# Parallel transformer block: rotary attention plus gated SiLU feed-forward, with residual

A Trainium2 kernel in raw Bass, and a series of changes to it. Each change is traced through the code, then its result is given.

The kernel runs the input in eight chunks of 512 tokens: each is normalised, split into fp16 high and low parts, transposed (by PE for the first chunk, by DMA from the sync queue for the others), projected to queries, keys and values, and passed through a gated feed-forward of `KH` = 6 hidden units. PE writes the eight PSUM banks: `project` uses banks 0 to 3, `gate_up` alternates between two bank pairs named in `GATE_BANKS`, `down` uses banks 4 and up, and `lead` starts the attention maxima early in banks 2 and 3. The scalar engine does normalisation, `silu` and the high parts, the vector engine does rotation, gating, moments and residual adds, and Pool does bias, value copies and the low parts of `qk` and `hid`. Attention then runs over 32 pairs of heads with score maxima, exponentials and an output projection. There is no scheduler, so every cross-engine order is a counting semaphore awaited with `wait_ge`.

## The inputs

The reference program's inputs, by name, type and shape:

~~~text
L0_attn_x: float32 [4, 1024, 256]
L0_attn_Wq: float32 [256, 256]
L0_attn_Wkv: float32 [256, 256]
L0_attn_Wout: float32 [256, 256]
L0_attn_bout: float32 [256]
L0_ffn_w_gate: int32 [768, 256]
L0_ffn_w_up: int32 [768, 256]
L0_ffn_w_down: int32 [256, 768]
~~~

## The kernel

This version passes the check below. Parts that the changes do not touch are left out, as marked.

~~~python
from contextlib import ExitStack
import numpy as np
import concourse.bass as bass
from concourse import mybir
ALU = mybir.AluOpType
ACT = mybir.ActivationFunctionType
AX = mybir.AxisListType
F32 = mybir.dt.float32
BF16 = mybir.dt.bfloat16
FP16 = mybir.dt.float16
I32 = mybir.dt.int32
P = 128
BATCH, SEQ, DIM = 4, 1024, 256
HEADS, DH = 16, 16
HIDDEN = 768
EPS = 1e-5
DEQUANT = 1.0 / 127.0
H_SCALE = 0.25
CHUNK = 512
CT = CHUNK // P
CPB = SEQ // CHUNK
BT = SEQ // P
NCHUNK = BATCH * CPB
KD = DIM // P
KH = HIDDEN // P
HG = HEADS * DH // P
HPG = P // DH
PAIRS = BATCH * HEADS // 2
PPB = HEADS // 2
RING = 4
STEPS = BT
NPART = 2
PROD = 3 * DH
MPARTS = 3
ROWS = PROD + MPARTS
HEAD_ROWS = 64
W_TOP = 4096.0
M_UNIT = (2.0 ** 15, 2.0 ** 5, 1.0)
MAXES = 2 * BT
LEAD = 13
INV_AT = 4
COPY_O_AT = 1
TILE_SLOT = 3
FIRST_SLOT = 2
FIRST = FIRST_SLOT * STEPS + 1
TURNS = PAIRS // RING - 1
LAG = 10
TILES_FROM = (LAG - FIRST_SLOT) // RING
LAST = FIRST_SLOT + TURNS * RING
CREDIT = 2
QH = SEQ // CHUNK
PER_STEP = 2 * QH
PBUF = 4
TILE_INDEX = 2 * (TILE_SLOT + 1)
WHOLE = None
VALUES = {PBUF + n: divmod(n, 2) for n in range(2 * STEPS)}
LAST_VALUES = {n: VALUES[n] for n in range(PBUF, 14)} | {14: (5, WHOLE), 15: (6, WHOLE), 16: (7, WHOLE)}
LOOP_TILES = PAIRS - LAG
BACK_ROWS = P - 2 * DH
LATE_AT = {6: 22, 11: 23}
FRONT_AT = {0: 2, 1: 3, 2: 4, 4: 5, 7: 6, 8: 7, 13: 0, 14: 1}
GATE_BANKS = (6, 0)
LEAD_BANK = 2
LEAD_FROM = CPB
UNITS = KH - 2
def build(nc, x, w_q, w_kv, w_out, b_out, w_gate, w_up, w_down, rope, ident, out):
    xt = x.rearrange("b (t p) d -> b p t d", p=P)
    out_t = out.rearrange("b (t p) d -> b p t d", p=P)
    parts_d = nc.dram_tensor("parts_d", [2, BATCH * HEADS, NPART * DH, SEQ], FP16).ap()
    o_d = nc.dram_tensor("o_d", [BATCH, HG, P, SEQ], F32).ap()
    o_heads = o_d.rearrange("b g (h d) (q n) -> (b g h) d q n", d=DH, q=QH)
    inv_d = nc.dram_tensor("inv_d", [BATCH * HEADS, SEQ], F32).ap()
    inv_groups = inv_d.rearrange("(b g h) n -> b g h n", g=HG, h=HPG)
    with ExitStack() as ctx:
        def sb(name, shape, dt):
            return ctx.enter_context(nc.sbuf_tensor(name, shape, dt))
        def sem(name):
            return ctx.enter_context(nc.semaphore(name))
# ... lines 79 to 109 left out
        def carve(words, dt, pattern=None, room=arena, **dims):
            a = room[:, used[0]:used[0] + words]
            used[0] += words
            if dt != F32:
                a = a.bitcast(dt)
            return a.rearrange(pattern, **dims) if pattern else a
# ... lines 116 to 180 left out
        ps = ctx.enter_context(nc.psum_tensor("ps", [P, 8, CHUNK], F32))
# ... lines 182 to 277 left out
        def bank_proj(t):
            return ps[:, t, :]
        def bank_gate(j):
            return ps[:, GATE_BANKS[j % 2], :]
        def bank_up(j):
            return ps[:, GATE_BANKS[j % 2] + 1, :]
        def bank_x(k):
            return ps[:, 4 + k, :]
        def bank_down(c, t):
            if c < NCHUNK - 1:
                return ps[:, 4 + t // 2, (t % 2) * DIM:(t % 2 + 1) * DIM]
            return ps[:, 4 + t, 0:DIM]
        def lead_units(c):
            n = max(c - LEAD_FROM, 0) * UNITS
            return range(n, n + UNITS if c + 1 < NCHUNK else 2 * LEAD) if c >= LEAD_FROM else range(0)
        def with_tile(p):
            return p >= LAG
        def pair_base(p):
            return PER_STEP * STEPS * p + max(p - LAG, 0)
        def place(p, kt, j):
            n = PER_STEP * kt + j
            return pair_base(p) + n + (n >= TILE_INDEX) * with_tile(p)
        def tile_place(p):
            return pair_base(p) + TILE_INDEX
        def score_bank(n):
            return 4 + n % 3
        @block.sync
        def _(sp):
            def store_chunk(b, s):
                c = b * CPB + s
                sp.wait_ge(qk_turned, 32 * (c + 1))
                for g in range(4):
                    for k in range(NPART):
                        dst = parts_d[g // HG, bass.ds((b * HG + g % HG) * HPG, HPG), k * DH:(k + 1) * DH,
                                      s * CHUNK:(s + 1) * CHUNK]
                        sp.dma_start(dst, parts[:, k, g, :]).then_inc(parts_stored[g], 16)
            def turn_qk(c):
                if c:
                    for g in range(4):
                        sp.wait_ge(parts_stored[g], 16 * NPART * c)
                sp.wait_ge(qk_hi_done, CT * (c + 1))
                sp.dma_start_transpose(parts[:, 0, :, :].rearrange("p g (t n) -> p (g t) n", t=CT),
                                       qk_hi.rearrange("p g t n -> p (g t n)")).then_inc(qk_turned, 16)
                sp.wait_ge(qk_lo_done, CT * (c + 1))
                sp.dma_start_transpose(parts[:, 1, :, :].rearrange("p g (t n) -> p (g t) n", t=CT),
                                       qk_lo.rearrange("p g t n -> p (g t n)")).then_inc(qk_turned, 16)
            def turn_x(c):
                if c >= 2:
                    sp.wait_ge(up_done, KH * (c - 1))
                sp.wait_ge(x_hi_done, c)
                sp.dma_start_transpose(xh[c % 2].rearrange("p k (t n) -> p (k t) n", t=CT),
                                       x_hi.rearrange("p k t n -> p (k t n)")).then_inc(x_turned, 16)
                sp.wait_ge(x_lo_done, c)
                sp.dma_start_transpose(xl[c % 2].rearrange("p k (t n) -> p (k t) n", t=CT),
                                       x_lo.rearrange("p k t n -> p (k t n)")).then_inc(x_turned, 16)
            def load_pair(p, ring):
                if p % PPB == 0:
                    for g in range(4):
                        sp.wait_ge(parts_stored[g], 16 * NPART * CPB * (p // PPB + 1))
                for a in range(2):
# ... lines 338 to 340 left out
                    for tile, first, part in ((qs, 0, q[0:DH, :]), (qs, DH, q), (ks, 0, k), (ks, 2 * DH, k[0:DH, :])):
                        n = part.shape[0]
                        sp.dma_start(tile[ring][top + first:top + first + n, :], part).then_inc(stacks_in[ring], 16)
            def turn_rows(p, slot):
                sp.wait_ge(msplit_done, p + 1)
                if p >= 2:
                    sp.wait_ge(m_in[(slot - 2) % RING], 32 * ((p - 2) // RING + 1))
                sp.dma_start_transpose(mrows[slot % 2][:, :, :], mparts[slot % 2][:, :]).then_inc(mturned, 16)
            def load_mrows(p, slot):
                sp.wait_ge(mturned, 16 * (p + 1))
                n = MPARTS * BT
                for a in range(2):
                    top = HEAD_ROWS * a + PROD
                    sp.dma_start(qs[slot % RING][top:top + MPARTS, :], mrows[slot % 2][a * n:(a + 1) * n, 0, :]
                                 ).then_inc(m_in[slot % RING], 16)
# ... lines 356 to 363 left out
            def store_inv(p, slot):
                sp.wait_ge(inv_done, p + 1)
                for half in range(QH):
                    tok = slice(half * CHUNK, (half + 1) * CHUNK)
                    sp.dma_start(inv_d[bass.ds(2 * p, 2), tok], invs[slot % 2][half * HEAD_ROWS:(half + 1) * HEAD_ROWS, :]
                                 ).then_inc(inv_stored[slot % 2], 16)
# ... lines 370 to 377 left out
            def store_res(b, t, n, k):
                if isinstance(n, int) and n >= LOOP_TILES:
                    sp.wait_ge(late_done, n - LOOP_TILES + 1)
                else:
                    sp.wait_ge(res_done, n + 1)
                sp.dma_start(out_t[bass.ds(b, 1), :, bass.ds(t, 1), :].rearrange("o p t d -> p (o t d)"),
                             res[k]).then_inc(res_free[k], 16)
            def load_x(c):
                sp.dma_start(x_all[:, c * CT:(c + 1) * CT, :],
                             xt[c // CPB][:, c % CPB * CT:(c % CPB + 1) * CT, :]).then_inc(x_in[c], 16)
# ... lines 388 to 397 left out
            sp.dma_start(int_d, w_down.rearrange("(k p) n -> p k n", p=P)).then_inc(ints_in[2], 16)
            for c in range(3, NCHUNK):
                load_x(c)
            for g in range(HG):
                sp.dma_start(wo[:, g, :], w_out[g * P:(g + 1) * P, :]).then_inc(wo_in[g], 16)
            sp.wait_ge(wlast_set, 1)
            for j in range(PER_STEP):
                head = HEADS - 2 + j % 2
                sp.dma_start(wlast[32 * j:32 * j + DH, :], w_out[head * DH:(head + 1) * DH, :]).then_inc(wlast_in, 16)
            sp.wait_ge(units_set, MPARTS)
            for i in range(RING):
                for a in range(2):
                    top = HEAD_ROWS * a + PROD
                    sp.dma_start(ks[i][top:top + MPARTS, :], unit_rows[:, :]).then_inc(units_in, 16)
            for c in range(NCHUNK):
                if c + 1 < NCHUNK:
                    turn_x(c + 1)
                else:
                    turn_rows(0, 0)
                    load_mrows(0, 0)
                turn_qk(c)
                store_chunk(c // CPB, c % CPB)
                if c + 1 == CPB:
                    for p in range(2):
                        load_pair(p, p)
            def load_last(g, landed):
                rows = P if g == 0 else BACK_ROWS
                for k in range(CPB):
                    tok = slice(k * CHUNK, (k + 1) * CHUNK)
                    sp.dma_start(olast[k][0:rows, g, :], o_d[BATCH - 1, g, 0:rows, tok]).then_inc(landed, 16)
# ... lines 428 to 430 left out
            def tile_of(n):
                return n // BT, n % BT, n, n % 2
            def load_next(p):
                n = p + 1 - LAG
                for q in (p - 3, p - 2):
                    sp.wait_ge(inv_stored[q % 2], 16 * QH * (q // 2 + 1))
                sp.wait_ge(divided, CREDIT + n - 1)
                load_tile(*tile_of(n)[0:2], n % 2)
# ... lines 439 to 484 left out
        def _(pe):
            def turn_first_x():
                pe.wait_ge(xn_ready, 1)
                for k in range(KD):
                    for t in range(CT):
                        mm = pe.transpose(bank_x(k)[:, t * P:(t + 1) * P], xn[:, t, k * P:(k + 1) * P], identf[:, :])
                        if k + t == 0:
                            mm.then_inc(wout_done, CREDIT)
                    mm.then_inc(xT_ready, 1)
            def project(c):
                if c:
                    pe.wait_ge(x_turned, 32 * c)
                else:
                    pe.wait_ge(xT_copied, 2 * KD)
                if c == 1:
                    pe.wait_ge(whi_done, 2)
                    pe.wait_ge(wlo_done, 2)
                for t in range(CT):
                    if c and t == 0:
                        pe.wait_ge(silu_done, KH * c)
                        pe.wait_ge(hid_done, KH * c)
                    if t == 2 and c > LEAD_FROM:
                        pe.wait_ge(max_done, UNITS * (c - LEAD_FROM))
                    tok = slice(t * P, (t + 1) * P)
                    for k in range(KD):
                        if c == 0:
                            mm = pe.matmul(bank_proj(t), xnT[:, k, tok], wqkv[:, k, :],
                                           start=(k == 0), stop=(k == KD - 1))
                        else:
                            hi, lo = xh[c % 2][:, k, tok], xl[c % 2][:, k, tok]
                            pe.matmul(bank_proj(t), hi, wqkv_hi[:, k, :], start=(k == 0), stop=False)
                            pe.matmul(bank_proj(t), hi, wqkv_lo[:, k, :], start=False, stop=False)
                            mm = pe.matmul(bank_proj(t), lo, wqkv_hi[:, k, :], start=False, stop=(k == KD - 1))
                    mm.then_inc(proj_done, 1)
            def gate_up(c, j):
                if c + j == 0:
                    pe.wait_ge(xl_ready, KD)
                    pe.wait_ge(wg_ready, 1)
                    pe.wait_ge(wud_ready, 1)
                elif j == 1:
                    pe.wait_ge(rope_read, CT * c + 2)
                elif j:
                    pe.wait_ge(silu_done, KH * c + j - 1)
                    pe.wait_ge(hid_done, KH * c + j - 1)
                for w, bank, done in ((wg, bank_gate(j), gate_done), (wu, bank_up(j), up_done)):
                    n = 0
                    for k in range(KD):
                        for xp in (xh[c % 2], xl[c % 2]):
                            mm = pe.matmul(bank, w[:, k, j * P:(j + 1) * P], xp[:, k, :],
                                           start=(n == 0), stop=(n == 2 * KD - 1))
                            n += 1
                    mm.then_inc(done, 1)
            def down(c, t):
                if t == 0:
                    pe.wait_ge(wud_ready, 2)
                    pe.wait_ge(hh_done, KH * (c + 1))
                    pe.wait_ge(hl_done, KH * (c + 1))
                    if c:
                        pe.wait_ge(y_done, CT * c)
                for n in range(2 * KH):
                    hp = (hh, hl)[n // KH]
                    mm = pe.matmul(bank_down(c, t), hp[:, n % KH, t * P:(t + 1) * P], wd[:, n % KH, :],
                                   start=(n == 0), stop=(n == 2 * KH - 1))
                mm.then_inc(down_done, 1)
            def down_most(c, t):
                if t == 0:
                    pe.wait_ge(hh_done, KH * (c + 1) - 1)
                    pe.wait_ge(hl_done, KH * (c + 1) - 1)
                    pe.wait_ge(y_done, CT * c)
                elif t == 2:
                    pe.wait_ge(silu_done, KH * c + 5)
                    pe.wait_ge(hid_done, KH * c + 5)
                for n in range(2 * (KH - 1)):
                    hp = (hh, hl)[n // (KH - 1)]
                    k = n % (KH - 1)
                    pe.matmul(bank_down(c, t), hp[:, k, t * P:(t + 1) * P], wd[:, k, :], start=(n == 0), stop=False)
            def down_rest(c, t):
                if t == 0:
                    pe.wait_ge(hh_done, KH * (c + 1))
                    pe.wait_ge(hl_done, KH * (c + 1))
                pe.matmul(bank_down(c, t), hh[:, KH - 1, t * P:(t + 1) * P], wd[:, KH - 1, :], start=False, stop=False)
                pe.matmul(bank_down(c, t), hl[:, KH - 1, t * P:(t + 1) * P], wd[:, KH - 1, :], start=False, stop=True
                          ).then_inc(down_done, 1)
            def lead(n):
                pl, kt, h = n // MAXES, n % MAXES // 2, n % 2
                if n % MAXES == 0:
                    pe.wait_ge(stacks_in[pl], 16 * 8)
                pe.wait_ge(max_done, n)
                for a in range(2):
                    top = HEAD_ROWS * a
                    mm = pe.matmul(ps[:, LEAD_BANK + a, :], qs[pl][top:top + PROD, kt * P:(kt + 1) * P],
                                   ks[pl][top:top + PROD, h * CHUNK:(h + 1) * CHUNK], start=True, stop=True)
                mm.then_inc(max_scores, 1)
# ... lines 578 to 582 left out
            pe.matmul(ps[:, 7, 0:2], onesf[:, :], wmax[:, :], start=True, stop=True).then_inc(wsum_done, 1)
            for c in range(NCHUNK):
                project(c)
                if c == 0:
                    pe.wait_ge(wsum_done, 2)
                else:
                    for t in range(CT):
                        down(c - 1, t)
                gate_up(c, 0)
                gate_up(c, 1)
                units = lead_units(c)
                for j in range(2, KH):
                    if units:
                        if j == 2:
                            pe.wait_ge(rope_read, CT * (c + 1))
                        lead(units[j - 2])
                    gate_up(c, j)
                for n in units[UNITS:]:
                    lead(n)
            def free(p, first, last):
                exps = 0
                for n in range(max(first, 0), last + 1):
                    q = p - (n < pair_base(p))
                    if with_tile(q) and n == tile_place(q):
                        pe.wait_ge(wout_copied, q - LAG + 1)
                    else:
                        k = n - pair_base(q)
                        k -= with_tile(q) and k > TILE_INDEX
                        exps = PER_STEP * STEPS * q + k + 1
                if exps:
                    pe.wait_ge(exp_done, exps)
            def scores(turn, ls, half):
                p = turn * RING + ls // STEPS
                ring = (ls // STEPS) % RING
                kt = ls % STEPS
                if isinstance(turn, int) and turn + ls == 0:
                    pe.wait_ge(y_done, CT * (NCHUNK - 1) + 2 + half)
                if kt == 0 and half == 0:
                    pe.wait_ge(m_in[ring], 32 * (turn + ls // (RING * STEPS) + 1))
                free(p, place(p, kt, 2 * half) - 3, place(p, kt, 2 * half + 1) - 3)
# ... lines 623 to 644 left out
            def maxima(turn, m, h):
                pl, kt = m // STEPS, m % STEPS
                p, ring, k = turn * RING + pl, pl % RING, 2 * kt + h
                n = MAXES * p + k
                if k == 0:
                    pe.wait_ge(stacks_in[ring], 16 * 8 * (turn + pl // RING + 1))
                if not isinstance(n, int) or n >= 2:
                    pe.wait_ge(max_done, n - 1)
                for a in range(2):
                    top = HEAD_ROWS * a
                    mm = pe.matmul(ps[:, 2 * h + a, :], qs[ring][top:top + PROD, kt * P:(kt + 1) * P],
                                   ks[ring][top:top + PROD, h * CHUNK:(h + 1) * CHUNK], start=True, stop=True)
                mm.then_inc(max_scores, 1)
# ... lines 658 to 671 left out
            def last_out(t):
                return ps[:, t // 2, (t % 2) * DIM:(t % 2 + 1) * DIM]
            def project_front(t):
                if t == 0:
                    pe.wait_ge(late_done, (BATCH - 1) * BT - LOOP_TILES)
                pe.matmul(last_out(t), olast[t // CT][:, 0, t % CT * P:(t % CT + 1) * P], wo[:, 0, :],
                          start=(t % 2 == 0), stop=False)
            def project_back(t):
                pe.matmul(last_out(t), olast[t // CT][0:BACK_ROWS, 1, t % CT * P:(t % CT + 1) * P], wo[0:BACK_ROWS, 1, :],
                          start=False, stop=False)
            def step(turn, ls, last_turn=False):
# ... lines 683 to 686 left out
                for half in range(2):
# ... lines 688 to 697 left out
                    elif p == 0 and slot:
                        if slot == 1:
                            pe.wait_ge(identh_ready, 1)
                            pe.wait_ge(y_done, CT * NCHUNK)
                        for k in range(KD):
                            pe.matmul(ps[:, 7, :], identh[:, :], wg[:, k, 0:CHUNK], start=True, stop=True)
# ... lines 704 to 761 left out
                               start=False, stop=(t % 2 == 1))
                if t % 2:
                    mm.then_inc(last_done, 1)
        @block.scalar
        def _(act):
            def roots(a, b):
                act.wait_ge(var_done, b + 1)
                act.activation(std[:, a:b], mv[:, a:b, 1], ACT.Sqrt, bias=epsb[:, 0:1]).then_inc(std_done, 1)
            def normalise(c):
                act.wait_ge(shift_done, 1 if c == 0 else 2 if c == 1 else 3 if c < 5 else 4)
                if c == 1:
                    act.wait_ge(xT_ready, KD)
                elif c:
                    act.wait_ge(x_lo_done, c - 1)
                for t in range(CT):
                    n = c * CT + t
                    ins = act.activation(xn[:, t, :], x_all[:, n, :], ACT.Identity, scale=rstd[:, n:n + 1],
                                         bias=shift[:, n:n + 1])
                ins.then_inc(xn_ready, 1)
            def copy_first_x(k):
                act.wait_ge(xT_ready, k + 1)
                act.activation(xnT[:, k, :], bank_x(k), ACT.Copy).then_inc(xT_copied, 1)
                act.activation(xh[0][:, k, :], bank_x(k), ACT.Copy).then_inc(xT_copied, 1)
            def high_x(c):
                if c == 1:
                    act.wait_ge(wg_ready, 1)
                else:
                    act.wait_ge(x_turned, 32 * (c - 1))
                act.wait_ge(xn_ready, c + 1)
                act.activation(x_hi.rearrange("p k t n -> p t k n"), xn.rearrange("p t (k n) -> p t k n", k=KD), ACT.Copy
                               ).then_inc(x_hi_done, 1)
            def high_w():
                act.wait_ge(proj_done, CT)
# ... lines 795 to 800 left out
            def second_scale():
                act.wait_ge(rope_read, CT)
                for o in range(2):
                    table = rope_sb[:, :, :, o, :]
                    act.activation(table, table, ACT.Copy, scale=wunit[:, o:o + 1]).then_inc(rope_scaled, 1)
            def silu(c, j):
                act.wait_ge(gate_done, KH * c + j + 1)
                act.wait_ge(hid_done, KH * c + max(j - 1, 0))
                act.activation(gact[j % 2][:, :], bank_gate(j), ACT.Silu, scale=DEQUANT).then_inc(silu_done, 1)
            def high(c, j):
                if j == 0:
                    act.wait_ge(down_done, CT * c)
                act.wait_ge(hid_done, KH * c + j + 1)
                act.activation(hh[:, j, :], hid[j % 3][:, :], ACT.Copy).then_inc(hh_done, 1)
            def high_qk(c):
                if c:
                    act.wait_ge(qk_turned, 32 * c)
                for t in range(CT):
                    act.wait_ge(rope_done, CT * c + t + 1)
                    act.activation(qk_hi[:, :, t, :], qk[:, t, :].rearrange("p (g n) -> p g n", g=4), ACT.Copy
                                   ).then_inc(qk_hi_done, 1)
# ... lines 822 to 828 left out
            for c in range(NCHUNK):
# ... lines 830 to 842 left out
                if c == 0:
                    high_w()
                for j in range(3, KH):
                    silu(c, j)
                    high(c, j - 1)
                if c == 0:
                    second_scale()
                high(c, KH - 1)
                if c < 2:
                    roots(2 * CT + 3 * CT * c, 2 * CT + 3 * CT * (c + 1))
            for g in range(HG):
                act.wait_ge(wo_in[g], 16)
            act.wait_ge(root_done, 1)
            act.activation(wo[:, :, :], wo[:, :, :], ACT.Copy, scale=scale[:, 0:1]).then_inc(wo_scaled, 1)
            act.wait_ge(wlast_in, 16 * PER_STEP)
            act.activation(wlast[:, :], wlast[:, :], ACT.Copy, scale=scale[:, 0:1]).then_inc(wo_scaled, 1)
            act.activation(warm[:, :], epsb[:, :], ACT.Exp)
            act.wait_ge(qk_turned, 32 * NCHUNK)
            def exps(turn, ls):
                pl = ls // STEPS
# ... lines 863 to 865 left out
                for j in range(PER_STEP):
                    if j == 0 and s >= PBUF:
                        act.wait_ge(pv_done, s - PBUF + 1)
                    if j % 2 == 0:
# ... lines 870 to 876 left out
            def copy_o(p, slot, turn):
                act.wait_ge(pv_done, STEPS * (p + 1))
                if p >= 2:
                    act.wait_ge(o_stored[slot % 2], 16 * (PER_STEP + 1) * (turn * (RING // 2) + slot // 2))
                act.activation(osb[slot % 2], ps[:, 7, :], ACT.Copy).then_inc(o_copied, 1)
            def copy_tile(n, k, bank):
                act.wait_ge(wout_done, CREDIT + n + 1)
                if n == 0:
                    act.wait_ge(wo_gain_done, 1)
                if n >= 2:
                    act.wait_ge(res_free[k], 16 * ((n - k) // 2))
                act.activation(res[k], ps[:, bank, 0:DIM], ACT.Copy, scale=wo_unit[:, 0:1]).then_inc(wout_copied, 1)
# ... lines 889 to 897 left out
        def _(dve):
            dve.memset(epsb[:, :], EPS).then_inc(var_done, 1)
            def moments(first, n):
                for t in range(first, first + n):
                    if t % CT == 0:
                        dve.wait_ge(x_in[t // CT], 16)
                    dve.bn_stats(stats[:, t, :], x_all[:, t, :]).then_inc(stats_done, 1)
                    if t > first:
                        dve.wait_ge(stats_done, t)
                        dve.bn_aggr(mv[:, t - 1, :], stats[:, t - 1, :]).then_inc(var_done, 1)
                dve.wait_ge(stats_done, t + 1)
                dve.bn_aggr(mv[:, t, :], stats[:, t, :]).then_inc(var_done, 1)
            def inverse(k, a, b):
                dve.wait_ge(std_done, k + 1)
                dve.reciprocal(rstd[:, a:b], std[:, a:b]).then_inc(rstd_done, 1)
                dve.wait_ge(rstd_done, k + 1)
                dve.scalar_tensor_tensor(shift[:, a:b], mv[:, a:b, 0], -1.0, rstd[:, a:b], ALU.mult, ALU.mult
                                         ).then_inc(shift_done, 1)
            def rotate(c, t):
                dve.wait_ge(proj_done, CT * c + t + 1)
                dve.wait_ge(rope_scaled, 2 if c == 0 else 4)
                src = bank_proj(t).rearrange("p (o h d) -> p o h d", o=2, d=DH)
                a = rope_a[t % 2].rearrange("p (o h d) -> p o h d", o=2, d=DH)
# ... lines 921 to 927 left out
                dve.tensor_tensor(b[:, :, :, half:DH], src[:, :, :, 0:half], sin[:, :, :, half:DH], ALU.mult
                                  ).then_inc(rope_read, 1)
            def rotated(c, t):
                if t == 0:
                    dve.wait_ge(qk_hi_done, CT * c)
                    dve.wait_ge(qk_lo_done, CT * c)
                    dve.wait_ge(v_kept, c)
                dve.wait_ge(rope_read, CT * c + t + 1)
                dve.tensor_tensor(qk[:, t, :], rope_a[t % 2], rope_b[t % 2], ALU.add).then_inc(rope_done, 1)
            def low_first_x(k):
                dve.wait_ge(xT_copied, 2 * (k + 1))
                dve.tensor_tensor(xl[0][:, k, :], xnT[:, k, :], xh[0][:, k, :], ALU.subtract).then_inc(xl_ready, 1)
            def low_x(c):
                if c == 1:
                    dve.wait_ge(wud_ready, 1)
                else:
                    dve.wait_ge(x_turned, 32 * (c - 1))
                dve.wait_ge(x_hi_done, c)
                dve.tensor_tensor(x_lo.rearrange("p k t n -> p t k n"), xn.rearrange("p t (k n) -> p t k n", k=KD),
                                  x_hi.rearrange("p k t n -> p t k n"), ALU.subtract).then_inc(x_lo_done, 1)
            def low_w(o):
                if o == 0:
                    dve.wait_ge(proj_done, CT)
                    dve.wait_ge(xl_ready, KD)
                    dve.wait_ge(wgain_done, 1)
                part = slice(o * DIM, (o + 1) * DIM)
                dve.wait_ge(whi_done, o + 1)
                dve.scalar_tensor_tensor(wqkv_lo[:, :, part], wqkv[:, :, part], wgain[:, o:o + 1],
                                         wqkv_hi[:, :, part], ALU.mult, ALU.subtract).then_inc(wlo_done, 1)
            def gated(c, j):
                dve.wait_ge(silu_done, KH * c + j + 1)
                dve.wait_ge(up_done, KH * c + j + 1)
                dve.wait_ge(hh_done, KH * c + max(j - 2, 0))
                dve.wait_ge(hl_done, KH * c + max(j - 2, 0))
                dve.scalar_tensor_tensor(hid[j % 3][:, :], bank_up(j), DEQUANT * H_SCALE, gact[j % 2][:, :],
                                         ALU.mult, ALU.mult).then_inc(hid_done, 1)
            def add_ffn(c, t):
                dve.wait_ge(down_done, CT * c + (t // 2 * 2 + 2 if c < NCHUNK - 1 else t + 1))
                if t == 0:
                    dve.wait_ge(biased, CT * (c + 1))
                row = x_all[:, c * CT + t, :]
                dve.scalar_tensor_tensor(row, bank_down(c, t), DEQUANT / H_SCALE, row, ALU.mult, ALU.add
                                         ).then_inc(y_done, 1)
            def rope_chunk(c):
                for t in range(CT):
                    rotate(c, t)
                    if t >= 1:
                        rotated(c, t - 1)
                    if c in (1, 2) and t == 1:
                        inverse(c + 1, 2 * CT + 3 * CT * (c - 1), 2 * CT + 3 * CT * c)
                rotated(c, CT - 1)
            def balance():
                for o in range(2):
                    dve.tensor_reduce(wmax[:, o:o + 1], wqkv[:, :, o * DIM:(o + 1) * DIM], AX.XY, ALU.max,
                                      apply_absolute_value=True).then_inc(wmax_done, 1)
                dve.wait_ge(wsum_done, 1)
                dve.tensor_scalar(wsum[:, :], ps[:, 7, 0:2], 1e-30, None, ALU.max).then_inc(wsum_done, 1)
                dve.wait_ge(wsum_done, 2)
                dve.reciprocal(ratio[:, 0:1], wsum[:, 0:1]).then_inc(wsum_done, 1)
                dve.wait_ge(wsum_done, 3)
                dve.tensor_tensor(ratio[:, 1:2], ratio[:, 0:1], wsum[:, 1:2], ALU.mult).then_inc(ratio_done, 1)
            def scale_rope(by):
                for o in range(2):
                    table = rope_sb[:, :, :, o, :]
                    dve.tensor_scalar(table, table, by[:, o:o + 1], None, ALU.mult).then_inc(rope_scaled, 1)
# ... lines 993 to 1001 left out
            def maxima(turn, m, h, bank):
                pl, kt = m // STEPS, m % STEPS
                k = 2 * kt + h
                p = turn * RING + pl
                n = MAXES * p + k
                dve.wait_ge(max_scores, n + 1)
                dve.tensor_reduce(negmax[pl % 2][:, h, :, kt], ps[:, bank:bank + 2, :],
                                  AX.X, ALU.max, negate=True).then_inc(max_done, 1)
                if k + 1 == MAXES:
                    combine(p, pl)
            def combine(p, pl):
                if not (isinstance(p, int) and p < 2):
                    dve.wait_ge(msplit_done, p - 1)
                dve.wait_ge(max_done, MAXES * (p + 1))
                dve.tensor_tensor(rowmax[pl % 2][:, :, :], negmax[pl % 2][:, 0, :, :], negmax[pl % 2][:, 1, :, :],
                                  ALU.min).then_inc(rowmax_done, 1)
            moments(0, CT)
            inverse(0, 0, CT)
            moments(CT, CT)
            inverse(1, CT, 2 * CT)
            dve.wait_ge(ident_in, 16)
            dve.tensor_copy(identh[:, :], identf[:, :]).then_inc(identh_ready, 1)
            dve.wait_ge(wqkv_in, 32)
            balance()
            first_scale()
            for k in range(KD):
                low_first_x(k)
            dve.wait_ge(ints_in[0], 16)
            dve.tensor_copy(wg[:, :, :], int_g).then_inc(wg_ready, 1)
            for c in range(NCHUNK):
                rope_chunk(c)
                if c:
                    for t in range(CT):
                        add_ffn(c - 1, t)
                gated(c, 0)
                gated(c, 1)
                units = lead_units(c)
                for j in range(2, KH):
                    if c + 1 < NCHUNK and j == 2:
                        low_x(c + 1)
                    if units:
                        n = units[j - 2]
                        maxima(0, n // 2, n % 2, LEAD_BANK)
                    if c == 1:
                        moments(2 * CT + 3 * (CT + j - 2), 3)
                    gated(c, j)
                    if c == 0 and j in (3, 4):
                        low_w(j - 3)
                if c == 0:
                    moments(2 * CT, 3 * CT)
                for n in units[UNITS:]:
                    maxima(0, n // 2, n % 2, LEAD_BANK)
            for t in range(CT):
                add_ffn(NCHUNK - 1, t)
            dve.wait_ge(wo_scaled, 1)
            dve.tensor_reduce(wo_max[:, 0:1], wo[:, :, :], AX.XY, ALU.max, apply_absolute_value=True
                              ).then_inc(wo_max_done, 1)
            def wo_range():
                dve.wait_ge(wo_sum, 1)
                dve.tensor_scalar(wo_unit[:, 0:1], ps[:, 7, 0:1], 1e-30, 1.0 / W_TOP, ALU.max, ALU.mult
                                  ).then_inc(wo_sum, 1)
            def wo_gain():
                dve.wait_ge(wo_sum, 2)
                dve.reciprocal(wo_unit[:, 1:2], wo_unit[:, 0:1]).then_inc(wo_gain_done, 1)
            def invert(p, slot):
                dve.wait_ge(o_stored[slot % 2], 16 * (PER_STEP + 1) * pairs_before(p, slot))
                if not isinstance(p, int) or p >= 2:
                    dve.wait_ge(inv_stored[slot % 2], 16 * QH * (pairs_before(p, slot) - 1))
                dve.reciprocal(invs[slot % 2], sums[slot % 2]).then_inc(inv_done, 1)
            def pairs_before(p, slot):
                return (p - slot % 2) // 2 + 1
# ... lines 1073 to 1091 left out
            def divide_last(g, landed, done):
                rows = P if g == 0 else BACK_ROWS
                dve.wait_ge(landed, 16 * 2 * CPB)
                for k in range(CPB):
                    dve.tensor_tensor(olast[k][0:rows, g, :], olast[k][0:rows, g, :], ilast[k][0:rows, g, :], ALU.mult
                                      ).then_inc(done, 1)
            def add_late(n):
                dve.wait_ge(wout_done, CREDIT + n + 1)
                dve.wait_ge(res_free[n % 2], 16 * (n // 2))
                dve.tensor_tensor(res[n % 2], ps[:, 0, 0:DIM], x_all[:, n, :], ALU.add).then_inc(late_done, 1)
# ... lines 1102 to 1115 left out
        def _(pool):
# ... lines 1117 to 1124 left out
            for i in range(2):
                ins = pool.memset(mparts[i][:, :], 0.0)
            ins.then_inc(divided, CREDIT)
            pool.wait_ge(divided, CREDIT)
            for w, of, i in ((wu, int_u, 1), (wd, int_d, 2)):
                pool.wait_ge(ints_in[i], 16)
                pool.tensor_copy(w[:, :, :], of).then_inc(wud_ready, 1)
            pool.wait_ge(bias_in, 16)
            def low_hid(c, j):
                pool.wait_ge(hh_done, KH * c + j + 1)
                if j == 0:
                    pool.wait_ge(down_done, CT * c)
                pool.tensor_tensor(hl[:, j, :], hid[j % 3][:, :], hh[:, j, :], ALU.subtract).then_inc(hl_done, 1)
            def low_qk(c, t):
                if c == 0 and t == 0:
                    pool.wait_ge(wud_ready, 2)
                elif t == 0:
                    pool.wait_ge(qk_turned, 32 * c)
                pool.wait_ge(qk_hi_done, CT * c + t + 1)
                pool.tensor_tensor(qk_lo[:, :, t, :], qk[:, t, :].rearrange("p (g n) -> p g n", g=4), qk_hi[:, :, t, :],
                                   ALU.subtract).then_inc(qk_lo_done, 1)
            def keep_values(c):
                pool.wait_ge(rope_done, CT * (c + 1))
                pool.tensor_copy(v_all[:, c * CT:(c + 1) * CT, :], qk[:, :, DIM:2 * DIM]).then_inc(v_kept, 1)
            def add_bias(c):
                pool.wait_ge(xn_ready, c + 1)
                for t in range(CT):
                    row = x_all[:, c * CT + t, :]
                    pool.tensor_tensor(row, row, bias[:, :], ALU.add).then_inc(biased, 1)
            def split_max(p, slot):
                pool.wait_ge(rowmax_done, p + 1)
                if not (isinstance(p, int) and p < 2):
                    pool.wait_ge(mturned, 16 * (p - 1))
                rm = rowmax[slot % 2][:, :, :]
# ... lines 1159 to 1163 left out
                pool.wait_ge(msplit, n + 2)
                pool.tensor_tensor(mrest[:, :, :], rm, mwhole[:, :, :], ALU.subtract).then_inc(msplit, 1)
                pool.wait_ge(msplit, n + 3)
                pool.tensor_tensor(mp[:, :, 1, :], mrest[:, :, :], munit[:, 2, :, :], ALU.mult).then_inc(msplit, 1)
                pool.wait_ge(msplit, n + 4)
                pool.tensor_tensor(mwhole[:, :, :], mp[:, :, 1, :], munit[:, 3, :, :], ALU.mult).then_inc(msplit, 1)
                pool.wait_ge(msplit, n + 5)
                pool.tensor_tensor(mp[:, :, 2, :], mrest[:, :, :], mwhole[:, :, :], ALU.subtract).then_inc(msplit_done, 1)
            for c in range(NCHUNK):
                add_bias(c)
                if c + 1 == NCHUNK:
                    split_max(0, 0)
                if c:
                    for t in range(CT):
                        low_qk(c, t)
                keep_values(c)
                for j in range(KH):
                    low_hid(c, j)
                    if c == 0 and 1 <= j <= CT:
                        low_qk(0, j - 1)
            def stage_values(p, batch, slot, pair):
                for a in range(2):
                    src = v_all[:, bass.ds(batch * BT, BT), bass.ds(pair * 2 * DH + a * DH, DH)]
                    ins = pool.tensor_copy(vstage[slot % 2][:, a, :, 0:DH], src)
                ins.then_inc(v_staged, 1)
            pool.wait_ge(y_done, CT * NCHUNK)
            for i in range(2):
                for a in range(2):
                    pool.memset(vstage[i][:, a, :, DH:2 * DH], 1.0).then_inc(ones_set, 1)
            pool.wait_ge(ones_set, 5)
            stage_values(0, 0, 0, 0)
            def divide(n, k):
# ... lines 1196 to 1198 left out
                if n >= LOOP_TILES:
                    div.then_inc(divided, 1)
                    return
                div.then_inc(quotient, 1)
                pool.wait_ge(quotient, 2 * n + 1)
                pool.tensor_copy(atile_hi[k], atile[k]).then_inc(quotient, 1)
                pool.wait_ge(quotient, 2 * n + 2)
                pool.tensor_tensor(atile_lo[k], atile[k], atile_hi[k], ALU.subtract).then_inc(divided, 1)
            def split_wo():
                pool.wait_ge(wo_gain_done, 1)
# ... lines 1209 to 1212 left out
                pool.wait_ge(wo_split, 2)
                pool.tensor_tensor(wo_lo[:, :, :], whole, wo_hi[:, :, :], ALU.subtract).then_inc(wo_split, 1)
            def add_tile(n, k, row):
                pool.wait_ge(wout_copied, n + 1)
                pool.tensor_tensor(res[k], res[k], x_all[:, bass.ds(row, 1), :].rearrange("p o d -> p (o d)"), ALU.add
                                   ).then_inc(res_done, 1)
# ... lines 1219 to 1256 left out
def kernel(L0_attn_x, L0_attn_Wq, L0_attn_Wkv, L0_attn_Wout, L0_attn_bout,
# ... lines 1258 to 1274 left out
    for name, a in laid_out.items():
        a = np.ascontiguousarray(a)
        arrays[f"{name}_dram"] = a
        args.append(nc.dram_tensor(f"{name}_dram", a.shape, mybir.dt.from_np(a.dtype), kind="ExternalInput").ap())
    args.append(nc.dram_tensor("out_dram", (BATCH, SEQ, DIM), F32, kind="ExternalOutput").ap())
# ... lines 1280 to 1283 left out
~~~

## The check

Each version is built for the chip and then run in the instruction-level simulator with its race detector on. The run must end, and the outputs must be finite and agree with the reference within bounds. A version can fail by a data race (a PSUM bank conflict among them), a semaphore race, a deadlock, NaN or inf, wrong values, a read of memory that it has not written, or a refusal by the build. The simulator fills memory that was never written with NaN and refuses most reads of bytes that still belong to an earlier tile.

## Change 1, to the kernel above

~~~diff
--- before.py
+++ after.py
@@ -59,7 +59,7 @@
 BACK_ROWS = P - 2 * DH
 LATE_AT = {6: 22, 11: 23}
 FRONT_AT = {0: 2, 1: 3, 2: 4, 4: 5, 7: 6, 8: 7, 13: 0, 14: 1}
-GATE_BANKS = (6, 0)
+GATE_BANKS = (0, 6)
 LEAD_BANK = 2
 LEAD_FROM = CPB
 UNITS = KH - 2
@@ -501,8 +501,8 @@
                     pe.wait_ge(wlo_done, 2)
                 for t in range(CT):
                     if c and t == 0:
-                        pe.wait_ge(silu_done, KH * c)
-                        pe.wait_ge(hid_done, KH * c)
+                        pe.wait_ge(silu_done, KH * c - 1)
+                        pe.wait_ge(hid_done, KH * c - 1)
                     if t == 2 and c > LEAD_FROM:
                         pe.wait_ge(max_done, UNITS * (c - LEAD_FROM))
                     tok = slice(t * P, (t + 1) * P)
@@ -521,9 +521,12 @@
                     pe.wait_ge(xl_ready, KD)
                     pe.wait_ge(wg_ready, 1)
                     pe.wait_ge(wud_ready, 1)
+                if j == 0:
+                    pe.wait_ge(rope_read, CT * c + 2)
                 elif j == 1:
-                    pe.wait_ge(rope_read, CT * c + 2)
-                elif j:
+                    pe.wait_ge(silu_done, KH * c)
+                    pe.wait_ge(hid_done, KH * c)
+                else:
                     pe.wait_ge(silu_done, KH * c + j - 1)
                     pe.wait_ge(hid_done, KH * c + j - 1)
                 for w, bank, done in ((wg, bank_gate(j), gate_done), (wu, bank_up(j), up_done)):
@@ -552,8 +555,8 @@
                     pe.wait_ge(hl_done, KH * (c + 1) - 1)
                     pe.wait_ge(y_done, CT * c)
                 elif t == 2:
-                    pe.wait_ge(silu_done, KH * c + 5)
-                    pe.wait_ge(hid_done, KH * c + 5)
+                    pe.wait_ge(silu_done, KH * (c + 1))
+                    pe.wait_ge(hid_done, KH * (c + 1))
                 for n in range(2 * (KH - 1)):
                     hp = (hh, hl)[n // (KH - 1)]
                     k = n % (KH - 1)
@@ -937,14 +940,6 @@
             def low_first_x(k):
                 dve.wait_ge(xT_copied, 2 * (k + 1))
                 dve.tensor_tensor(xl[0][:, k, :], xnT[:, k, :], xh[0][:, k, :], ALU.subtract).then_inc(xl_ready, 1)
-            def low_x(c):
-                if c == 1:
-                    dve.wait_ge(wud_ready, 1)
-                else:
-                    dve.wait_ge(x_turned, 32 * (c - 1))
-                dve.wait_ge(x_hi_done, c)
-                dve.tensor_tensor(x_lo.rearrange("p k t n -> p t k n"), xn.rearrange("p t (k n) -> p t k n", k=KD),
-                                  x_hi.rearrange("p k t n -> p t k n"), ALU.subtract).then_inc(x_lo_done, 1)
             def low_w(o):
                 if o == 0:
                     dve.wait_ge(proj_done, CT)
@@ -1034,17 +1029,17 @@
                     for t in range(CT):
                         add_ffn(c - 1, t)
                 gated(c, 0)
+                if c == 1:
+                    moments(5 * CT, 2)
                 gated(c, 1)
                 units = lead_units(c)
                 for j in range(2, KH):
-                    if c + 1 < NCHUNK and j == 2:
-                        low_x(c + 1)
                     if units:
                         n = units[j - 2]
                         maxima(0, n // 2, n % 2, LEAD_BANK)
+                    gated(c, j)
                     if c == 1:
-                        moments(2 * CT + 3 * (CT + j - 2), 3)
-                    gated(c, j)
+                        moments(5 * CT + 2 * (j - 1), 4 if j + 1 == KH else 2)
                     if c == 0 and j in (3, 4):
                         low_w(j - 3)
                 if c == 0:
@@ -1143,6 +1138,13 @@
                 pool.wait_ge(qk_hi_done, CT * c + t + 1)
                 pool.tensor_tensor(qk_lo[:, :, t, :], qk[:, t, :].rearrange("p (g n) -> p g n", g=4), qk_hi[:, :, t, :],
                                    ALU.subtract).then_inc(qk_lo_done, 1)
+            def low_x(c):
+                if c >= 2:
+                    pool.wait_ge(x_turned, 32 * (c - 1))
+                pool.wait_ge(x_hi_done, c)
+                for k in range(KD):
+                    ins = pool.tensor_tensor(x_lo[:, k, :, :], xn[:, :, k * P:(k + 1) * P], x_hi[:, k, :, :], ALU.subtract)
+                ins.then_inc(x_lo_done, 1)
             def keep_values(c):
                 pool.wait_ge(rope_done, CT * (c + 1))
                 pool.tensor_copy(v_all[:, c * CT:(c + 1) * CT, :], qk[:, :, DIM:2 * DIM]).then_inc(v_kept, 1)
@@ -1177,6 +1179,8 @@
                     for t in range(CT):
                         low_qk(c, t)
                 keep_values(c)
+                if c + 1 < NCHUNK:
+                    low_x(c + 1)
                 for j in range(KH):
                     low_hid(c, j)
                     if c == 0 and 1 <= j <= CT:
~~~

The change swaps `GATE_BANKS`, adjusts the waits in `project`, `gate_up` and `down_most` to match, moves `low_x` from the vector engine to Pool, and regroups `moments` in the second chunk. Two things are to be checked: whether every earlier access to the bytes of `x_lo` has finished before `low_x(1)` writes them, and whether each PSUM bank's last reader has finished before `project` or `gate_up` overwrites it.

`for w, of, i in ((wu, int_u, 1), (wd, int_d, 2)):` makes Pool copy `int_u` and then `int_d`, each copy adding one to `wud_ready`. The deleted vector `low_x` held its first write behind `dve.wait_ge(wud_ready, 1)`, so `x_lo` takes arena bytes that the `int_u` copy reads. Pool's `low_x` at `c == 1` waits only for `x_hi_done` at 1. That count follows `wg_ready` and `xn_ready`, and Pool's earlier waits on `bias_in`, `xn_ready` and `rope_done` rest on loads, `normalise` and `project(0)`. None contains `wud_ready`.

The banks hold. Unit 4 is last in banks 0 and 1 and brings both counts to `KH * c - 1`; `gate_up(c, 0)` waits for two `rotate` reads, and `gate_up(c, 1)` for unit 5.

The write of `x_lo` therefore has no order against the completed read of `int_u`, which is a data race. By the Trainium skill's "GPSIMD Engine Reference", each core finishes its share of an instruction before its next one on the same partitions, so on a chip the overlap may be harmless; the check's rule is what breaks.

Verdict: it fails with a data race.

Result: the version failed with a data race.

~~~text
RaceCondition: Single-core race (core 0)
WRITE(arena) without proper synchronization with prior op READ(arena) which is Pool instruction #16, but this WRITE is only synchronized with Pool instructions through #15.
Prior Instruction I-12557 :  PL TensorCopy wait:S[ints_in1]>=16 out=[dt.float16@side_set+1536:[[17408, 128], [1, 1536]]] in=[dt.int32@arena_set+1536:[[15360, 128], [1, 1536]]]  update:S[wud_ready]++1
Current Instruction I-12569 :  PL TensorTensor wait:S[x_hi_done]>=1 out=[dt.float16@arena_set+5120:[[30720, 128], [1, 512]]] in=[dt.float32@arena_set+4608:[[15360, 128], [256, 4], [1, 128]], dt.float16@arena_set+2048:[[30720, 128], [1, 512]]] op=AluOpType.subtract 
~~~

## Change 2, to the kernel above

~~~diff
--- before.py
+++ after.py
@@ -521,9 +521,12 @@
                     pe.wait_ge(xl_ready, KD)
                     pe.wait_ge(wg_ready, 1)
                     pe.wait_ge(wud_ready, 1)
+                if j == 0:
+                    pe.wait_ge(rope_read, CT * c + 2)
                 elif j == 1:
-                    pe.wait_ge(rope_read, CT * c + 2)
-                elif j:
+                    pe.wait_ge(silu_done, KH * c)
+                    pe.wait_ge(hid_done, KH * c)
+                else:
                     pe.wait_ge(silu_done, KH * c + j - 1)
                     pe.wait_ge(hid_done, KH * c + j - 1)
                 for w, bank, done in ((wg, bank_gate(j), gate_done), (wu, bank_up(j), up_done)):
@@ -552,8 +555,8 @@
                     pe.wait_ge(hl_done, KH * (c + 1) - 1)
                     pe.wait_ge(y_done, CT * c)
                 elif t == 2:
-                    pe.wait_ge(silu_done, KH * c + 5)
-                    pe.wait_ge(hid_done, KH * c + 5)
+                    pe.wait_ge(silu_done, KH * (c + 1))
+                    pe.wait_ge(hid_done, KH * (c + 1))
                 for n in range(2 * (KH - 1)):
                     hp = (hh, hl)[n // (KH - 1)]
                     k = n % (KH - 1)
~~~

The change makes `gate_up` wait on `rope_read` at `j == 0`, on the previous chunk's `silu_done` and `hid_done` at `j == 1`, and raises the `t == 2` waits in `down_most`. Two things are to be checked: whether banks 0 and 1 are free of `rotate` reads before `gate_up(c, 1)` writes them, and whether every raised count can be reached without depending on the waiting instruction.

`GATE_BANKS = (6, 0)` puts even units in banks 6 and 7 and odd units in banks 0 and 1. `rotate(c, 0)` reads bank 0 and `rotate(c, 1)` reads bank 1, each adding one to `rope_read`. PE now waits for `CT * c + 2` ahead of `gate_up(c, 0)`, and PE meets its waits in program order, so that count also stands ahead of `gate_up(c, 1)`. Unit 5 of the previous chunk was covered when `project(c)` waited for `KH * c`. Both banks are free.

The `rope_read` count needs `project(c)`, already issued, and `rope_scaled`. For chunk 0, `first_scale()` precedes the `wg` copy that `gate_up(0, 0)` awaits anyway; later chunks use `second_scale` of chunk 0. `gated(c, 0)` comes after all four rotates. The `j == 1` counts repeat those of `project(c)` and are 0 in chunk 0.

In `down_most`, 47 becomes 48. `silu(7, 5)` and `gated(7, 5)` use `gate_up(7, 5)` from the chunk loop, and `gated(7, 5)` asks for `hh_done` and `hl_done` at 45, so no `down` of chunk 7 is needed.

Verdict: it passes the check.

Result: the version passed the check.

## Change 3, to the kernel above

~~~diff
--- before.py
+++ after.py
@@ -501,8 +501,8 @@
                     pe.wait_ge(wlo_done, 2)
                 for t in range(CT):
                     if c and t == 0:
-                        pe.wait_ge(silu_done, KH * c)
-                        pe.wait_ge(hid_done, KH * c)
+                        pe.wait_ge(silu_done, KH * c - 1)
+                        pe.wait_ge(hid_done, KH * c - 1)
                     if t == 2 and c > LEAD_FROM:
                         pe.wait_ge(max_done, UNITS * (c - LEAD_FROM))
                     tok = slice(t * P, (t + 1) * P)
~~~

The change lowers by one the `silu_done` and `hid_done` counts that `project` waits for before the first matmul of each chunk after the first. Two things are to be checked: whether `gate_up(c, 0)` finds banks 6 and 7 fully read, and whether the lowered counts cover the last reads of banks 0 and 1 by `silu` and `gated` before `project` writes there.

`GATE_BANKS = (6, 0)` places units 0, 2 and 4 in banks 6 and 7. Unit 4 of chunk c - 1 is the fifth of six, and its `silu` and `gated` bring both counts to `KH * c - 1`, which `project(c)` awaits. `down(c - 1, t)` writes only banks 4 and 5 there, so `gate_up(c, 0)` finds its banks read.

Unit 5 puts its gate product in bank 0 and its up product in bank 1, and its readers are the sixth. At `c == 1` PE waits for `silu_done` and `hid_done` at 5, then `project(1)` writes bank 0. `silu(0, 5)` needs `gate_done` at 6 and `hid_done` at 4, so it can be reading bank 0 at that moment. `x_turned` rests on chunk 1's splits, `whi_done` on `high_w` before `silu(0, 3)`, and `wlo_done` on `low_w` after `gated(0, 4)`; none covers it.

`gated(0, 5)` on bank 1 is equally uncovered, but `t` = 0 writes first. The Trainium skill's "PSUM — Partial Sum Buffer" says such a meeting is not arbitrated and can corrupt the read.

Verdict: it fails with a data race.

Result: the version failed with a data race.

~~~text
PsumBankConflict: PSUM bank conflict (core 0): PE WRITE(ps) and the earlier Activation READ(ps) both use PSUM bank 0, partitions 0-31, and nothing orders them: the earlier instruction is Activation instruction #32 and engine PE is only synchronized with Activation instructions through #30. Two engines may not access one 2048-byte PSUM bank within the same 32-partition quadrant at the same time, reads included and whether or not their bytes overlap (here partitions 0-127 on Activation and 0-127 on PE): the bank is one single-ported RAM per partition and the hardware does not arbitrate. On trn2 the NEFF runs to completion and NRT reports TRAINIUM_NC_ERROR_TYPE_PSUM_COLLISION (NRT_EXEC_COMPLETED_WITH_ERR, code 1004), a colliding read can return corrupted data and a colliding Activation or DVE write is mostly dropped; measured for every pairing of a PE write, an Activation read or write and a DVE read or write in one block, clean across quadrants and across banks. Order the two with a semaphore wait, or put them on different banks. (neuron-cc's scheduler fences such pairs, in a pass concourse does not run; Tile serializes the accesses to each PSUM bank.)
[cut]
~~~

## Change 4, on top of change 2

~~~diff
--- before.py
+++ after.py
@@ -59,7 +59,7 @@
 BACK_ROWS = P - 2 * DH
 LATE_AT = {6: 22, 11: 23}
 FRONT_AT = {0: 2, 1: 3, 2: 4, 4: 5, 7: 6, 8: 7, 13: 0, 14: 1}
-GATE_BANKS = (6, 0)
+GATE_BANKS = (0, 6)
 LEAD_BANK = 2
 LEAD_FROM = CPB
 UNITS = KH - 2
@@ -501,8 +501,8 @@
                     pe.wait_ge(wlo_done, 2)
                 for t in range(CT):
                     if c and t == 0:
-                        pe.wait_ge(silu_done, KH * c)
-                        pe.wait_ge(hid_done, KH * c)
+                        pe.wait_ge(silu_done, KH * c - 1)
+                        pe.wait_ge(hid_done, KH * c - 1)
                     if t == 2 and c > LEAD_FROM:
                         pe.wait_ge(max_done, UNITS * (c - LEAD_FROM))
                     tok = slice(t * P, (t + 1) * P)
@@ -1037,17 +1037,17 @@
                     for t in range(CT):
                         add_ffn(c - 1, t)
                 gated(c, 0)
+                if c == 1:
+                    moments(5 * CT, 2)
                 gated(c, 1)
                 units = lead_units(c)
                 for j in range(2, KH):
-                    if c + 1 < NCHUNK and j == 2:
-                        low_x(c + 1)
                     if units:
                         n = units[j - 2]
                         maxima(0, n // 2, n % 2, LEAD_BANK)
+                    gated(c, j)
                     if c == 1:
-                        moments(2 * CT + 3 * (CT + j - 2), 3)
-                    gated(c, j)
+                        moments(5 * CT + 2 * (j - 1), 4 if j + 1 == KH else 2)
                     if c == 0 and j in (3, 4):
                         low_w(j - 3)
                 if c == 0:
@@ -1146,6 +1146,15 @@
                 pool.wait_ge(qk_hi_done, CT * c + t + 1)
                 pool.tensor_tensor(qk_lo[:, :, t, :], qk[:, t, :].rearrange("p (g n) -> p g n", g=4), qk_hi[:, :, t, :],
                                    ALU.subtract).then_inc(qk_lo_done, 1)
+            def low_x(c):
+                if c == 1:
+                    pool.wait_ge(wud_ready, 2)
+                else:
+                    pool.wait_ge(x_turned, 32 * (c - 1))
+                pool.wait_ge(x_hi_done, c)
+                for k in range(KD):
+                    ins = pool.tensor_tensor(x_lo[:, k, :, :], xn[:, :, k * P:(k + 1) * P], x_hi[:, k, :, :], ALU.subtract)
+                ins.then_inc(x_lo_done, 1)
             def keep_values(c):
                 pool.wait_ge(rope_done, CT * (c + 1))
                 pool.tensor_copy(v_all[:, c * CT:(c + 1) * CT, :], qk[:, :, DIM:2 * DIM]).then_inc(v_kept, 1)
@@ -1180,6 +1189,8 @@
                     for t in range(CT):
                         low_qk(c, t)
                 keep_values(c)
+                if c + 1 < NCHUNK:
+                    low_x(c + 1)
                 for j in range(KH):
                     low_hid(c, j)
                     if c == 0 and 1 <= j <= CT:
~~~

The change swaps `GATE_BANKS`, lowers the counts `project` waits for by one, issues `low_x` from Pool instead of the vector engine, and regroups the second chunk's `moments` calls. Two things are to be checked: whether `silu_done` and `hid_done` at `KH * c - 1` cover the last reads of banks 0 and 1, and whether Pool's `low_x(c + 1)` ahead of `low_hid` closes no cycle of waits.

With `GATE_BANKS = (0, 6)` units 0, 2 and 4 fill banks 0 and 1, and units 1, 3 and 5 fill banks 6 and 7. The last readers of banks 0 and 1 in chunk c - 1 are `silu(c - 1, 4)` and `gated(c - 1, 4)`, the fifth of six, which bring both counts to `KH * c - 1`. `project(c)` waits for exactly that. `gate_up(c, 0)` returns to those banks after `rope_read` at `CT * c + 2`, and `gate_up(c, 1)` enters banks 6 and 7 at `KH * c`, unit 5's count.

Pool's `low_x(c + 1)` waits for `x_hi_done` at c + 1, and for its own two copies or for `x_turned` at `32 * c`, which sync issues one chunk earlier. In the version it starts from, the vector engine awaited the same `x_hi_done` ahead of `gated(c, 2)`, so `high_x(c + 1)` needs no later unit. `hl_done` of chunk c is first required by `gated(c, 3)`, so no wait leads back to `low_hid(c, 0)`. The `moments` calls still cover tiles 20 to 31 once each.

Verdict: it passes the check.

Result: the version passed the check.

## Change 5, on top of change 4

~~~diff
--- before.py
+++ after.py
@@ -61,6 +61,7 @@
 FRONT_AT = {0: 2, 1: 3, 2: 4, 4: 5, 7: 6, 8: 7, 13: 0, 14: 1}
 GATE_BANKS = (0, 6)
 LEAD_BANK = 2
+ROOTS = ((2 * CT, 4 * CT), (4 * CT, 8 * CT))
 LEAD_FROM = CPB
 UNITS = KH - 2
 def build(nc, x, w_q, w_kv, w_out, b_out, w_gate, w_up, w_down, rope, ident, out):
@@ -290,6 +291,8 @@
         def lead_units(c):
             n = max(c - LEAD_FROM, 0) * UNITS
             return range(n, n + UNITS if c + 1 < NCHUNK else 2 * LEAD) if c >= LEAD_FROM else range(0)
+        def lead_at(c):
+            return 3 if c == LEAD_FROM else 1 if c + 1 == NCHUNK else 2
         def with_tile(p):
             return p >= LAG
         def pair_base(p):
@@ -410,12 +413,15 @@
                     top = HEAD_ROWS * a + PROD
                     sp.dma_start(ks[i][top:top + MPARTS, :], unit_rows[:, :]).then_inc(units_in, 16)
             for c in range(NCHUNK):
+                if c + 1 == NCHUNK:
+                    turn_rows(0, 0)
+                    load_mrows(0, 0)
+                if c:
+                    turn_qk(c)
                 if c + 1 < NCHUNK:
                     turn_x(c + 1)
-                else:
-                    turn_rows(0, 0)
-                    load_mrows(0, 0)
-                turn_qk(c)
+                if c == 0:
+                    turn_qk(0)
                 store_chunk(c // CPB, c % CPB)
                 if c + 1 == CPB:
                     for p in range(2):
@@ -592,15 +598,14 @@
                     for t in range(CT):
                         down(c - 1, t)
                 gate_up(c, 0)
-                gate_up(c, 1)
                 units = lead_units(c)
-                for j in range(2, KH):
-                    if units:
-                        if j == 2:
-                            pe.wait_ge(rope_read, CT * (c + 1))
-                        lead(units[j - 2])
+                if units:
+                    pe.wait_ge(rope_read, CT * (c + 1))
+                for j in range(1, KH):
+                    if j - lead_at(c) in range(len(units)):
+                        lead(units[j - lead_at(c)])
                     gate_up(c, j)
-                for n in units[UNITS:]:
+                for n in units[KH - lead_at(c):]:
                     lead(n)
             def free(p, first, last):
                 exps = 0
@@ -771,7 +776,7 @@
                 act.wait_ge(var_done, b + 1)
                 act.activation(std[:, a:b], mv[:, a:b, 1], ACT.Sqrt, bias=epsb[:, 0:1]).then_inc(std_done, 1)
             def normalise(c):
-                act.wait_ge(shift_done, 1 if c == 0 else 2 if c == 1 else 3 if c < 5 else 4)
+                act.wait_ge(shift_done, 1 if c == 0 else 2 if c == 1 else 3 if c < 4 else 4)
                 if c == 1:
                     act.wait_ge(xT_ready, KD)
                 elif c:
@@ -852,7 +857,8 @@
                     second_scale()
                 high(c, KH - 1)
                 if c < 2:
-                    roots(2 * CT + 3 * CT * c, 2 * CT + 3 * CT * (c + 1))
+                    roots(*ROOTS[c])
+                    act.activation(warm[:, :], epsb[:, :], ACT.Silu)
             for g in range(HG):
                 act.wait_ge(wo_in[g], 16)
             act.wait_ge(root_done, 1)
@@ -940,14 +946,6 @@
             def low_first_x(k):
                 dve.wait_ge(xT_copied, 2 * (k + 1))
                 dve.tensor_tensor(xl[0][:, k, :], xnT[:, k, :], xh[0][:, k, :], ALU.subtract).then_inc(xl_ready, 1)
-            def low_x(c):
-                if c == 1:
-                    dve.wait_ge(wud_ready, 1)
-                else:
-                    dve.wait_ge(x_turned, 32 * (c - 1))
-                dve.wait_ge(x_hi_done, c)
-                dve.tensor_tensor(x_lo.rearrange("p k t n -> p t k n"), xn.rearrange("p t (k n) -> p t k n", k=KD),
-                                  x_hi.rearrange("p k t n -> p t k n"), ALU.subtract).then_inc(x_lo_done, 1)
             def low_w(o):
                 if o == 0:
                     dve.wait_ge(proj_done, CT)
@@ -977,7 +975,7 @@
                     if t >= 1:
                         rotated(c, t - 1)
                     if c in (1, 2) and t == 1:
-                        inverse(c + 1, 2 * CT + 3 * CT * (c - 1), 2 * CT + 3 * CT * c)
+                        inverse(c + 1, *ROOTS[c - 1])
                 rotated(c, CT - 1)
             def balance():
                 for o in range(2):
@@ -1033,26 +1031,28 @@
             dve.tensor_copy(wg[:, :, :], int_g).then_inc(wg_ready, 1)
             for c in range(NCHUNK):
                 rope_chunk(c)
-                if c:
+                if c > 1:
                     for t in range(CT):
                         add_ffn(c - 1, t)
                 gated(c, 0)
-                if c == 1:
-                    moments(5 * CT, 2)
-                gated(c, 1)
                 units = lead_units(c)
-                for j in range(2, KH):
-                    if units:
-                        n = units[j - 2]
+                for j in range(1, KH):
+                    if j - lead_at(c) in range(len(units)):
+                        n = units[j - lead_at(c)]
                         maxima(0, n // 2, n % 2, LEAD_BANK)
                     gated(c, j)
-                    if c == 1:
-                        moments(5 * CT + 2 * (j - 1), 4 if j + 1 == KH else 2)
+                    if c == 1 and j == 1:
+                        for t in range(CT):
+                            add_ffn(0, t)
+                    elif c == 1:
+                        moments(4 * CT + 3 * (j - 2), 3)
                     if c == 0 and j in (3, 4):
                         low_w(j - 3)
                 if c == 0:
-                    moments(2 * CT, 3 * CT)
-                for n in units[UNITS:]:
+                    moments(2 * CT, 2 * CT)
+                elif c == 1:
+                    moments(7 * CT, CT)
+                for n in units[KH - lead_at(c):]:
                     maxima(0, n // 2, n % 2, LEAD_BANK)
             for t in range(CT):
                 add_ffn(NCHUNK - 1, t)
@@ -1193,8 +1193,9 @@
                     low_x(c + 1)
                 for j in range(KH):
                     low_hid(c, j)
-                    if c == 0 and 1 <= j <= CT:
-                        low_qk(0, j - 1)
+                if c == 0:
+                    for t in range(CT):
+                        low_qk(0, t)
             def stage_values(p, batch, slot, pair):
                 for a in range(2):
                     src = v_all[:, bass.ds(batch * BT, BT), bass.ds(pair * 2 * DH + a * DH, DH)]
~~~

The change regroups `roots`, `inverse` and `moments` through `ROOTS`, shifts lead units through `lead_at`, reorders `turn_qk`, `turn_x`, `add_ffn` and `low_qk`, and adds a `Silu` activation on `warm`. Two things are to be checked: whether the new orders on the sync, Pool and vector engines close no cycle of waits, and whether each `normalise` waits for the `shift_done` count covering its tiles.

For c = 1 to 6 sync runs `turn_qk(c)` ahead of `turn_x(c + 1)`. Its `qk_hi_done` and `qk_lo_done` counts are met by `low_qk(c, 3)`, which Pool issues before `low_x(c + 1)`, so the `x_lo_done` that `turn_x(c + 1)` awaits already followed them. In chunk 0 `turn_qk(0)` stays last, and `qk_lo_done` at 4 is wanted only there and by `rotated(1, 0)`, behind `gated(0, 5)`; `low_hid(0, 5)` needs neither. `add_ffn(0, t)` follows `gated(1, 1)` and needs `down(0, t)`, issued before `gate_up(1, 0)`. PE and the vector engine share `lead_at`, so `lead` and `maxima` keep one order, and the `rope_read` count that PE now awaits ahead of `gate_up(c, 1)` comes from rotates that stand before `gated(c, 0)`. No cycle closes.

The four `inverse` calls cover tiles 0 to 3, 4 to 7, 8 to 15 and 16 to 31, bringing `shift_done` to 1, 2, 3 and 4. `roots` waits for `var_done` at 17 and 33, which the `moments` calls reach. `normalise(c)` asks for 1, 2, 3 for chunks 2 and 3, then 4. `normalise(4)` already waits for `x_lo_done` at 3, which follows `keep_values(2)` and so that last `inverse`.

Verdict: it passes the check.

Result: the version passed the check.
